# Two-layer perceiver block with attention, retention and top-two mixture of experts

A Trainium2 kernel in raw Bass, and a series of changes to it. Each change is traced through the code, then its result is given.

The kernel runs two layers over 512 tokens: cross-attention, attention or retention, and a top-two mixture of eight experts. For each expert layer the vector engine turns the routing into `meta` (tiles per expert, first tile, running end) and `rid` (the row of each token copy). The Pool queue scatters token rows into `xg`, keeps four weight slots `slot[s]` filled and gathers results from `yg`, while the sync engine loads 128-row tiles into `xrow`. The tensor, scalar and vector engines each run a loop over experts and tiles, and the scalar queue stores each finished tile into `yg`. Counting semaphores such as `slot{s}_in`, `y_evac{l}` and `y_stored{l}` order the engines, and `link` makes the vector engine wait for its own earlier instruction.

## The inputs

The reference program's inputs, by name, type and shape:

~~~text
x: float32 [8, 64, 256]
ctx_1024: float32 [8, 256, 256]
mask_BxS_ff1: float32 [8, 64]
mask_BxS2_ik0: int32 [8, 256]
L0_xattn_Ws: float32 [256, 256]
L0_xattn_W: float32 [256, 256]
L0_xattn_w: float32 [256, 1]
L0_xattn_b: float32 [1, 256]
L0_xattn_Wcw: float32 [1, 256]
L0_xattn_bcw: float32 [1]
L0_xattn_Wcb: float32 [1, 256]
L0_xattn_bcb: float32 [1]
L0_attn_W_qkv: float32 [768, 256]
L0_attn_b_qkv: float32 [768]
L0_attn_W_out: float32 [256, 256]
L0_attn_b_out: float32 [256]
L0_ffn_gate_w: float32 [256, 8]
L0_ffn_gate_b: float32 [8]
L0_ffn_w1: float32 [8, 256, 512]
L0_ffn_b1: float32 [8, 512]
L0_ffn_w2: float32 [8, 256, 512]
L0_ffn_b2: float32 [8, 512]
L0_ffn_wg: float32 [8, 512, 512]
L0_ffn_bg: float32 [8, 512]
L0_ffn_w3: float32 [8, 512, 256]
L0_ffn_b3: float32 [8, 256]
L1_xattn_ws_w: float32 [256, 4096]
L1_xattn_sa_wq: float32 [256, 256]
L1_xattn_sa_wk: float32 [256, 256]
L1_xattn_sa_wv: float32 [256, 256]
L1_xattn_qa_q: float32 [64, 256]
L1_xattn_qa_wk: float32 [256, 256]
L1_xattn_qa_wv: float32 [256, 256]
L1_xattn_mn_w: float32 [64, 256]
L1_xattn_hn_w: float32 [64, 256]
L1_attn_Wq: float32 [16, 256, 16]
L1_attn_Wk: float32 [16, 256, 16]
L1_attn_Wv: float32 [16, 256, 16]
L1_attn_gn_weight: float32 [256]
L1_attn_gn_bias: float32 [256]
L1_attn_Wout: float32 [256, 256]
L1_ffn_w_gate: float32 [256, 8]
L1_ffn_w1: float32 [8, 256, 1024]
L1_ffn_b1: float32 [8, 1024]
L1_ffn_w2: float32 [8, 1024, 256]
L1_ffn_b2: float32 [8, 256]
~~~

## The kernel

This version passes the check below. Parts that the changes do not touch are left out, as marked.

~~~python
from contextlib import ExitStack
import numpy as np
import concourse.bass as bass
from concourse import mybir
F32 = mybir.dt.float32
I32 = mybir.dt.int32
U32 = mybir.dt.uint32
ALU = mybir.AluOpType
ACT = mybir.ActivationFunctionType
AX_X = mybir.AxisListType.X
P = 128
B, S, D, T = 8, 64, 256, 256
TOK = B * S
NQ = TOK // P
KT = D // P
H, HD = 16, D // 16
HH = H // KT
STRIDE, WIN = 8, 16
NWIN = T // STRIDE
TPAD = T + STRIDE
E = 8
F0 = 512
F1 = 1024
NT_MAX = 16
NEG = -1e30
NT_ROWS = NT_MAX + 4
LN_EPS, GN_EPS, RMS_EPS = 1e-5, 1e-5, 1.1920929e-07
SLOTS = 4
W_COLS = dict(Ws=KT * D, W=KT * D, wvec=KT, bvec=KT)
C_COLS = dict(ident=P, tri=P, ones=P, gmean=P, bmean=P, pmask=2 * P, hmask=HH, decay=KT * HH * S,
              iota=E)
V_COLS = dict(qkv=KT * 3 * D, wo=KT * D, bqk=4, wcw=D, wcb=D, bcw=1, bcb=1, bv=D, bo=D,
              gw0=KT * E, gb0=E, gw1=KT * E, qawk=KT * D, qawv=KT * D, qaq=KT * P, mnw=D, hnw=D,
              gnw=KT, gnb=KT)
R_COLS = dict(rq=KT * D, rk=KT * D, rv=KT * D, ro=KT * D)
E0_COLS = dict(w1=KT * F0, w2=KT * F0, wg=4 * F0, w3=4 * D, b1=4, b2=4, bg=4, b3=D)
E1_COLS = dict(w1=KT * F1, w2=8 * D, b1=8, b2=D)
def offsets(cols):
    at, out = 0, {}
    for name, n in cols.items():
        out[name] = (at, n)
        at += n
    return out, at
W_AT, W_N = offsets(W_COLS)
C_AT, C_N = offsets(C_COLS)
V_AT, V_N = offsets(V_COLS)
R_AT, R_N = offsets(R_COLS)
E0_AT, E0_N = offsets(E0_COLS)
E1_AT, E1_N = offsets(E1_COLS)
def perceiver(nc, x_in, ctx_rows, ctx_cols, mask_in, w_in, c_in, v_in, r_in, ws_in, e0_in, e1_in, out):
    with ExitStack() as ctx:
        def sb(name, shape, dt=F32):
            return ctx.enter_context(nc.sbuf_tensor(name, shape, dt))
        sems = {}
        def sem(name):
            if name not in sems:
                sems[name] = ctx.enter_context(nc.semaphore(name))
            return sems[name]
        bank = [ctx.enter_context(nc.psum_tensor(f"bank{i}", [P, 512], F32)) for i in range(8)]
        xg = [nc.dram_tensor(f"expert_rows{l}", [NT_ROWS * P, D], F32).ap() for l in range(2)]
        yg = [nc.dram_tensor(f"expert_out{l}", [NT_ROWS * P, D], F32).ap() for l in range(2)]
        w_sb = sb("w_sb", [P, W_N])
        c_sb = sb("c_sb", [P, C_N])
        v_sb = sb("v_sb", [P, V_N])
        def W(name, *dims):
            return _view(w_sb, W_AT[name], dims)
        def C(name, *dims):
            return _view(c_sb, C_AT[name], dims)
        def V(name, *dims):
            return _view(v_sb, V_AT[name], dims)
        def R(name, *dims):
            return _view(v_sb, R_AT[name], dims)
        x = sb("x", [P, NQ, D])
        ln = sb("ln", [P, NQ, D])
        lnT = sb("lnT", [P, KT, TOK])
        bn = sb("bn", [P, NQ, 6])
        mv = sb("mv", [P, NQ, 2])
        veps = sb("veps", [P, NQ])
        mhalf = sb("mhalf", [P, 16])
        token = sb("token", [P, 1])
        rstd = sb("rstd", [P, NQ])
        zeros = sb("zeros", [P, D])
        memn = sb("memn", [P, NQ, D])
        arena_a = sb("arena_a", [P, 4 * 2048 + B * 512])
        hbuf = arena_a[:, 0:4 * 2048].rearrange("p (s g k t) -> p s g k t", s=SLOTS, g=4, k=KT)
        txt = arena_a[:, 4 * 2048:].rearrange("p (q k b t) -> p q k b t", q=NQ, k=KT, b=2)
        tmp = arena_a[:, 2 * E0_N:2 * E0_N + NQ * D].rearrange("p (q d) -> p q d", q=NQ)
        arena_s = sb("arena_s", [P, 2 * E0_N])
        slot = [arena_s[:, 0:E0_N], arena_s[:, E0_N:2 * E0_N],
                arena_a[:, 0:E0_N], arena_a[:, E0_N:2 * E0_N]]
        arena_b = sb("arena_b", [P, 11264])
        at = [0]
        def carve(n):
            a = at[0]
            at[0] += n
            assert at[0] <= 11264, at[0]
            return arena_b[:, a:a + n]
        ctxT = carve(KT * B * TPAD).rearrange("p (k b t) -> p k b t", k=KT, b=B)
        ctxN = carve(B * 2 * D).rearrange("p (b h d) -> p b h d", b=B, h=2)
        txs = carve(KT * 2 * T).rearrange("p (k b t) -> p k b t", k=KT, b=2)
        rho = carve(NQ * T).rearrange("p (q t) -> p q t", q=NQ)
        fts = carve(KT * P).rearrange("p (k f) -> p k f", k=KT)
        attT = carve(2 * P).rearrange("p (h f) -> p h f", h=2)
        at[0] = 0
        blk = carve(HH * TOK).rearrange("p (h t) -> p h t", h=HH)
        vblk = carve(B * D).rearrange("p (b g c e) -> p b g c e", b=B, g=H // 2, c=2)
        qT = carve(KT * TOK).rearrange("p (k t) -> p k t", k=KT)
        kT = carve(KT * TOK).rearrange("p (k t) -> p k t", k=KT)
# ... lines 109 to 124 left out
        wbs = sb("wbs", [P, NQ, 2])
        junk = sb("junk", [P, D])
        hmx = sb("hmx", [P, 2, HH])
        hsum = sb("hsum", [P, 2, HH])
# ... lines 129 to 137 left out
        def carve_c(*dims):
            n = int(np.prod(dims))
            a = ca[0]
            ca[0] += n
            return _view(arena_c, (a, n), dims if len(dims) > 1 else ())
# ... lines 143 to 172 left out
        block = blk_ctx
        def bc(ap, axis, n):
            a = ap.unsqueeze(axis)
            shape = list(a.shape)
            shape[axis] = n
            return a.broadcast_to(shape)
        def experts(l, slot_of, at_of):
            def view(s, name, *dims):
                a, n = at_of[name]
                return _view(slot_of[s], (a, n), dims)
            return view
        E0 = experts(0, slot, E0_AT)
        E1 = experts(1, slot, E1_AT)
        @block.sync
        def _(sp):
# ... lines 188 to 191 left out
                sp.dma_start(ctxT[:, k, :, 0:T], ctx_cols[:, k]).then_inc(sem("ctxT_in"), 16)
            sp.dma_start(ctxN, ctx_rows).then_inc(sem("ctxN_in"), 16)
            sp.dma_start(v_sb[:], v_in).then_inc(sem("v_in"), 16)
            with sp.Fori(0, NQ) as p:
                sp.wait_ge(sem("ws_used"), p)
                sp.dma_start(ws_sb[:], ws_in[bass.ds(p, 1)].rearrange("o p k d -> (o p) k d")).then_inc(sem("ws_in"), 16)
            sp.wait_ge(sem("o_mm0"), NQ)
            sp.dma_start(v_sb[:, 0:R_N], r_in).then_inc(sem("r_in"), 16)
            for l in range(2):
                sp.wait_ge(sem(f"meta{l}"), 1)
                sp.wait_ge(sem(f"scattered{l}"), 16 * 2 * NQ)
                with sp.Fori(0, 2) as half:
                    for s in range(SLOTS):
                        e = half * SLOTS + s
                        nt = sp.value_load(meta[0:1, 0, bass.ds(e, 1)], min_val=1, max_val=4)
                        first = sp.value_load(meta[0:1, 1, bass.ds(e, 1)], min_val=0, max_val=NT_MAX)
                        with sp.Fori(0, nt) as t:
                            n = first + t
                            sp.wait_ge(sem(f"row_used{l}"), n)
                            sp.dma_start(xrow[:], xg[l][bass.ds(n * P, P), :]).then_inc(sem(f"row_in{l}"), 16)
            sp.wait_ge(sem("x_done"), 1)
            sp.dma_start(out.rearrange("(q p) d -> p q d", p=P), x[:]).then_inc(sem("out_done"), 16)
            sp.wait_ge(sem("out_done"), 16)
        @block.gpsimd
        def _(pool):
            def rsqrt(k, dst, src, n):
                pool.wait_ge(sem("var_ready"), k + 1)
                pool.tensor_tensor(dst, src, mhalf[:, 0:n], ALU.pow).then_inc(sem("rstd_ready"), 1)
            passes = [0]
            def passed():
                passes[0] += 1
                pool.tensor_tensor(token[:], mhalf[:, 0:1], mhalf[:, 0:1], ALU.add).then_inc(sem("passed"), 1)
                pool.wait_ge(sem("passed"), passes[0])
            pool.memset(mhalf[:], -0.5).then_inc(sem("pool_const"), 1)
            pool.memset(zeros[:], 0.0).then_inc(sem("pool_const"), 1)
            pool.memset(ctxT[:, :, :, T:TPAD], 0.0).then_inc(sem("pool_const"), 1)
            pool.dma_start(mask_sb[:], mask_in).then_inc(sem("mask_in"), 16)
            pool.wait_ge(sem("pool_const"), 3)
            rsqrt(0, rstd[:], veps[:], NQ)
            for l in range(2):
                for rows in (xg[l], yg[l]):
                    pool.dma_start(rows.rearrange("(n p) d -> p n d", p=P),
                                   bc(zeros[:], 1, NT_ROWS)).then_inc(sem("rows_zero"), 16)
            for s in range(2):
                pool.dma_start(slot[s][:, 0:E0_N], e0_in[s]).then_inc(sem(f"slot{s}_in"), 16)
            pool.wait_ge(sem("slot_free"), SLOTS + NQ * 32)
            pool.wait_ge(sem("staged"), 2 * NQ)
            for s in range(2, SLOTS):
                pool.dma_start(slot[s][:, 0:E0_N], e0_in[s]).then_inc(sem(f"slot{s}_in"), 16)
            rsqrt(1, rstd[:], veps[:], NQ)
            pool.wait_ge(sem("x1_ready"), NQ)
            pool.memset(vblk[:], 0.0).then_inc(sem("vblk_zero"), 1)
            def route(l, k, n_in):
                rsqrt(k, rstd[:], veps[:], NQ)
                pool.wait_ge(sem("rows_zero"), 64)
                pool.wait_ge(sem("ln_ready"), 4 * (n_in + 1))
                pool.wait_ge(sem(f"rid{l}"), 1)
                for q in range(NQ):
                    for c in range(2):
                        pool.indirect_dma_start(
                            out=xg[l], out_offset=bass.IndirectOffsetOnAxis(ap=rid[:, 2 * q + c:2 * q + c + 1], axis=0),
                            in_=ln[:, q, :], in_offset=None).then_inc(sem(f"scattered{l}"), 16)
            def more_weights(l, e_in, n_cols, next_in, next_cols):
                for e in range(E):
                    s = e % SLOTS
                    end = pool.value_load(meta[0:1, 2, e:e + 1], min_val=1, max_val=NT_MAX)
                    if e + SLOTS < E:
                        pool.wait_ge(sem(f"y_evac{l}"), end)
                        passed()
                        pool.dma_start(slot[s][:, 0:n_cols], e_in[e + SLOTS]).then_inc(sem(f"slot{s}_in"), 16)
                    elif next_in is not None:
                        pool.wait_ge(sem(f"y_evac{l}"), end)
                        passed()
                        pool.dma_start(slot[s][:, 0:next_cols], next_in[s]).then_inc(sem(f"slot{s}_in"), 16)
            def gather(l):
                end = pool.value_load(meta[0:1, 2, E - 1:E], min_val=E, max_val=NT_MAX)
                pool.wait_ge(sem(f"y_stored{l}"), end * 16)
                passed()
                for q in range(NQ):
                    for c in range(2):
                        pool.indirect_dma_start(
                            out=yk[:, q, c, :], out_offset=None, in_=yg[l],
                            in_offset=bass.IndirectOffsetOnAxis(ap=rid[:, 2 * q + c:2 * q + c + 1], axis=0)
                        ).then_inc(sem(f"gathered{l}"), 16)
            route(0, 2, 2)
            pool.wait_ge(sem(f"meta0"), 1)
            rsqrt(3, rinv[:], veps[:], NQ)
            more_weights(0, e0_in, E0_N, e1_in, E1_N)
            gather(0)
            rsqrt(4, rstd[:], veps[:], NQ)
            rsqrt(5, rinv[:], veps[:], NQ)
            rsqrt(6, rstd[:], veps[:], NQ)
            pool.wait_ge(sem("x_ready"), 4)
            pool.memset(vz[:], 0.0).then_inc(sem("vz_zero"), 1)
            rsqrt(7, grs[:].rearrange("p k b -> p (k b)"), gvar[:].rearrange("p k b -> p (k b)"), KT * B)
            route(1, 8, 5)
            pool.wait_ge(sem(f"meta1"), 1)
            more_weights(1, e1_in, E1_N, None, 0)
            gather(1)
        @block.scalar
        def _(act):
            def lnT_half(k):
                act.wait_ge(sem("tr_ready"), k + 1)
                act.activation(lnT[:, 0, :], bank[0][:], ACT.Copy).then_inc(sem("lnT0_ready"), 1)
            def ffn_loop(l, tile_body):
                act.wait_ge(sem(f"meta{l}"), 1)
                with act.Fori(0, 2) as half:
                    for s in range(SLOTS):
                        e = half * SLOTS + s
                        nt = act.value_load(meta[0:1, 0, bass.ds(e, 1)], min_val=1, max_val=4)
                        first = act.value_load(meta[0:1, 1, bass.ds(e, 1)], min_val=0, max_val=NT_MAX)
                        with act.Fori(0, nt) as t:
                            tile_body(s, first + t)
# ... lines 305 to 381 left out
            def store(l, n):
                act.wait_ge(sem(f"y_evac{l}"), n + 1)
                act.dma_start(yg[l][bass.ds(n * P, P), :], yrow[:]).then_inc(sem(f"y_stored{l}"), 16)
            def tile1(s, n):
                act.wait_ge(sem("y_mm1"), n)
                for m in range(8):
                    act.wait_ge(sem("h_mm"), n * 4 + (m // 2 + 1))
                    act.activation(hT[:, m, :], bank[1 + m // 2][:, (m % 2) * P:(m % 2 + 1) * P], ACT.Gelu,
                                   bias=E1(s, "b1")[:, m:m + 1]).then_inc(sem("h_done"), 1)
                store(1, n)
            for s in range(SLOTS):
                act.wait_ge(sem(f"slot{s}_in"), 16)
            ffn_loop(0, tile0)
            for q in range(NQ):
# ... lines 396 to 413 left out
            for s in range(SLOTS):
                act.wait_ge(sem(f"slot{s}_in"), 16 * 3)
            ffn_loop(1, tile1)
        @block.tensor
        def _(pe):
            ident = C("ident")
            def ln_transpose(k, n):
                for q in range(NQ):
                    pe.wait_ge(sem("ln_ready"), 4 * n + q + 1)
                    for kt in range(KT):
                        ins = pe.transpose(bank[kt][:, q * P:(q + 1) * P], ln[:, q, kt * P:(kt + 1) * P], ident)
                ins.then_inc(sem("tr_ready"), 1)
            def project(dst, w, o, m=P):
                for kt in range(KT):
                    ins = pe.matmul(dst, w[:, kt, o:o + m], lnT[:, kt, :], start=(kt == 0), stop=(kt == KT - 1))
                return ins
            pe.wait_ge(sem("c_in"), 16)
            ln_transpose(0, 0)
            for half in ("lnT0_ready", "lnT1_ready"):
                pe.wait_ge(sem(half), 1)
            pe.wait_ge(sem("w_in"), 16)
            Wf, Ws = W("W", KT, D), W("Ws", KT, D)
# ... lines 436 to 449 left out
            for m in range(KT):
                pe.matmul(bank[2 + m][:, 0:D], zeros[:, 0:P], zeros[:], start=True, stop=False)
            pe.wait_ge(sem("wz_ready"), 1)
            with pe.Fori(0, NQ) as p:
                pe.wait_ge(sem("rho_evac"), p)
                pe.wait_ge(sem("ws_in"), (p + 1) * 16)
                for j in range(32):
                    pe.wait_ge(sem("h_tanh"), p * 32 + (j + 1))
                    for k in range(KT):
                        for g in range(4):
                            ins = pe.matmul(bank[0][32 * g:32 * g + 32, 0:T], wz[:, k, 31 - j:63 - j],
                                            hbuf[:, j % SLOTS, g, k, :], start=(j == 0 and k == 0),
                                            stop=(j == 31 and k == KT - 1))
                    ins.then_inc(sem("slot_free"), 1)
                    if j < 16:
# ... lines 465 to 470 left out
            for m in range(KT):
                ins = pe.matmul(bank[2 + m][:, 0:D], zeros[:, 0:P], zeros[:], start=False, stop=True)
            ins.then_inc(sem("sm_mm"), 1)
            pe.wait_ge(sem("ctxN_in"), 16)
# ... lines 475 to 489 left out
            ln_transpose(1, 1)
            for half in ("lnT0_ready", "lnT1_ready"):
                pe.wait_ge(sem(half), 2)
            pe.wait_ge(sem("v_in"), 16)
            qkv = V("qkv", KT, 3 * D)
# ... lines 495 to 542 left out
            def out_proj(l, w):
                pe.wait_ge(sem(f"oT_ready{l}"), 2)
                for q in range(NQ):
                    for k in range(KT):
                        ins = pe.matmul(bank[2 * l + 4 - 4 * l + q // 2][:, (q % 2) * D:(q % 2 + 1) * D],
                                        oT[:, k, q * P:(q + 1) * P], w[:, k, :], start=(k == 0), stop=(k == KT - 1))
                    ins.then_inc(sem(f"o_mm{l}"), 1)
            out_proj(0, V("wo", KT, D))
            def route(l, k, n):
                ln_transpose(k, n)
                for half in ("lnT0_ready", "lnT1_ready"):
                    pe.wait_ge(sem(half), k + 1)
                g = V(f"gw{l}", KT, E)
                for q in range(NQ):
                    for kt in range(KT):
                        ins = pe.matmul(bank[7][:, q * E:(q + 1) * E], lnT[:, kt, q * P:(q + 1) * P], g[:, kt, :],
                                        start=(kt == 0), stop=(kt == KT - 1))
                ins.then_inc(sem(f"lg_mm{l}"), 1)
                pe.wait_ge(sem(f"sel{l}"), 1)
                ones, tri = C("ones"), C("tri")
                for q in range(NQ):
                    for i in range(q + 1):
                        pe.matmul(bank[7][:, 64 + q * E:64 + (q + 1) * E], ones if i < q else tri, sel[:, i, :],
                                  start=(i == 0), stop=(i == q))
                for i in range(NQ):
                    ins = pe.matmul(bank[7][:, 128:128 + E], ones, sel[:, i, :], start=(i == 0), stop=(i == NQ - 1))
                ins.then_inc(sem(f"pos_mm{l}"), 1)
# ... lines 570 to 578 left out
                for kt in range(KT):
                    ins = pe.matmul(bank[6][:, h * D:(h + 1) * D], smT[:, kt, h * P:(h + 1) * P], qawv[:, kt, :],
                                    start=(kt == 0), stop=(kt == KT - 1))
                ins.then_inc(sem("qv_mm"), 1)
            pe.wait_ge(sem("qkT_ready"), 2)
            for kt in range(KT):
                ins = pe.matmul(bank[4][:, 0:D], qaq[:, kt, :], qkT[:, kt, :],
                                start=(kt == 0), stop=(kt == KT - 1))
            ins.then_inc(sem("ms_mm"), 1)
            pe.wait_ge(sem("mem_norm"), 1)
            for h in range(2):
                ins = pe.transpose(bank[5][:, h * P:(h + 1) * P],
                                   mpr[:, 4 * h:4 * h + 4, :].rearrange("p b n -> p (b n)"), ident)
            ins.then_inc(sem("mp_tr"), 1)
            pe.wait_ge(sem("ptm_ready"), 1)
            pe.wait_ge(sem("qv_ready"), 2)
            for q in range(NQ):
                pe.matmul(bank[2 + q // 2][:, (q % 2) * D:(q % 2 + 1) * D], ptm[:, q, :], qv[:, q // 2, :],
                          start=True, stop=True).then_inc(sem("mem_mm"), 1)
            pe.wait_ge(sem("mem_sq"), NQ)
            pe.matmul(bank[7][:, 192:192 + NQ], C("bmean"), ssq[:], start=True, stop=True).then_inc(sem("mss_mm"), 1)
            def ffn_loop(l, tile_body):
                pe.wait_ge(sem(f"meta{l}"), 1)
                with pe.Fori(0, 2) as half:
                    for s in range(SLOTS):
                        e = half * SLOTS + s
                        nt = pe.value_load(meta[0:1, 0, bass.ds(e, 1)], min_val=1, max_val=4)
                        first = pe.value_load(meta[0:1, 1, bass.ds(e, 1)], min_val=0, max_val=NT_MAX)
                        with pe.Fori(0, nt) as t:
                            n = first + t
                            pe.wait_ge(sem(f"slot{s}_in"), half * 16 + 16 * (1 + 2 * l))
                            pe.wait_ge(sem(f"row_in{l}"), n * 16 + 16)
                            pe.wait_ge(sem(f"xT_done{l}"), n)
                            for kt in range(KT):
                                ins = pe.transpose(bank[0][:, kt * P:(kt + 1) * P], xrow[:, kt * P:(kt + 1) * P], ident)
                            ins.then_inc(sem(f"row_used{l}"), 1)
                            tile_body(s, n)
            def down(l, s, n, act_sb, w, K, done):
                pe.wait_ge(sem(f"y_evac{l}"), n)
                for k in range(K):
                    pe.wait_ge(sem(done), n * K + (k + 1))
                    ins = pe.matmul(bank[7][:, 0:D], act_sb[:, k, :], w[:, k, :], start=(k == 0), stop=(k == K - 1))
                ins.then_inc(sem(f"y_mm{l}"), 1)
            def tile0(s, n):
                w1, w2, wg = E0(s, "w1", KT, F0), E0(s, "w2", KT, F0), E0(s, "wg", 4, F0)
                pe.wait_ge(sem("xT_done0"), n + 1)
                for m in range(4):
                    if m < 2:
                        pe.wait_ge(sem("z_done"), n * 4)
                    else:
                        pe.wait_ge(sem("z_done"), n * 4 + (m - 1))
                    for i, w in enumerate((w1, w2)):
                        for kt in range(KT):
                            ins = pe.matmul(bank[1 + 2 * i + m % 2][:, 0:P], w[:, kt, m * P:(m + 1) * P], xT[:, kt, :],
                                            start=(kt == 0), stop=(kt == KT - 1))
                    ins.then_inc(sem("x12_mm"), 1)
                pe.wait_ge(sem("s_done"), n * 4)
                for k in range(4):
                    pe.wait_ge(sem("z_done"), n * 4 + (k + 1))
                    for m in range(4):
                        ins = pe.matmul(bank[5 + m // 2][:, (m % 2) * P:(m % 2 + 1) * P],
                                        wg[:, k, m * P:(m + 1) * P], zT[:, k, :], start=(k == 0 and m % 2 == 0),
                                        stop=(k == 3), skip_group_check=True)
                        if k == 3 and m % 2 == 1:
                            ins.then_inc(sem("g_mm"), 1)
                down(0, s, n, sT, E0(s, "w3", 4, D), 4, "s_done")
            def tile1(s, n):
                w1 = E1(s, "w1", KT, F1)
                pe.wait_ge(sem("h_done"), n * 8)
                pe.wait_ge(sem("xT_done1"), n + 1)
                for m in range(8):
                    for kt in range(KT):
                        ins = pe.matmul(bank[1 + m // 2][:, (m % 2) * P:(m % 2 + 1) * P], w1[:, kt, m * P:(m + 1) * P],
                                        xT[:, kt, :], start=(kt == 0), stop=(kt == KT - 1))
                    if m % 2 == 1:
                        ins.then_inc(sem("h_mm"), 1)
                down(1, s, n, hT, E1(s, "w2", 8, D), 8, "h_done")
# ... lines 656 to 658 left out
            ln_transpose(3, 4)
            for half in ("lnT0_ready", "lnT1_ready"):
                pe.wait_ge(sem(half), 4)
            pe.wait_ge(sem("r_in"), 16)
            for k in range(KT):
# ... lines 664 to 683 left out
            def values1(i):
                k, q = i // NQ, i % NQ
                pe.wait_ge(sem("sc_decay"), i + 1)
                if i == 0:
                    pe.wait_ge(sem("vz_ready"), 2 * NQ)
                if q == 0 and k == 1:
                    pe.wait_ge(sem("o_evac1"), 2)
                for g in range(4):
# ... lines 692 to 715 left out
        def _(dve):
            chained = [0]
            def link(ins):
                chained[0] += 1
                ins.then_inc(sem("dve_chain"), 1)
                dve.wait_ge(sem("dve_chain"), chained[0])
# ... lines 722 to 733 left out
            def lnT_half(k):
                dve.wait_ge(sem("tr_ready"), k + 1)
                dve.tensor_copy(lnT[:, 1, :], bank[1][:]).then_inc(sem("lnT1_ready"), 1)
# ... lines 737 to 775 left out
            for q in range(NQ):
                dve.wait_ge(sem("txth_mm"), q + 1)
                for c, w in enumerate(("wcw", "wcb")):
                    dve.tensor_tensor_reduce(out=junk[:] if c else tmp[:, q, :], in0=bank[5 + q % 2][:, 0:D], in1=V(w),
                                             scale=1.0, scalar=0.0, op0=ALU.mult, op1=ALU.add,
                                             accum_out=dots[:, q, c:c + 1]).then_inc(sem("dots_ready"), 1)
# ... lines 782 to 790 left out
            def masked(l, srcT):
                def one(k):
                    if k:
                        dve.wait_ge(sem(f"sc_mm{l}"), NQ)
                    for h in range(HH):
                        ins = dve.tensor_scalar(blk[:, h, :], srcT[:, k, :], C("hmask")[:, h:h + 1], None, ALU.mult)
                    ins.then_inc(sem(f"blk_ready{l}"), 1)
                return one
# ... lines 799 to 814 left out
            def shift0(i):
                dve.wait_ge(sem("sc_mm0"), i + 1)
                sc = bank[4 + i % 2][:].rearrange("p (h m) -> p h m", h=HH)
                link(dve.tensor_reduce(hmx[:, i % 2, :], sc, AX_X, ALU.max))
                if i >= 2:
                    dve.wait_ge(sem("pr_tr"), i - 1)
                dve.tensor_tensor(pr[:, i % 2, :].rearrange("p (h m) -> p h m", h=HH), sc,
                                  bc(hmx[:, i % 2, :], 2, S), ALU.subtract).then_inc(sem("sc_shift"), 1)
            def norm0(i):
                dve.wait_ge(sem("sc_exp"), i + 1)
                v = pr[:, i % 2, :].rearrange("p (h m) -> p h m", h=HH)
                link(dve.tensor_reduce(hsum[:, i % 2, :], v, AX_X, ALU.add))
                link(dve.reciprocal(hinv[:, i % 2, :], hsum[:, i % 2, :]))
                dve.tensor_tensor(v, v, bc(hinv[:, i % 2, :], 2, S), ALU.mult).then_inc(sem("sc_norm"), 1)
            shift0(0)
            for i in range(1, 2 * NQ):
# ... lines 831 to 835 left out
            def add_out(l, bias, n):
                if bias is not None:
                    for q in range(NQ):
                        ins = dve.tensor_tensor(x[:, q, :], x[:, q, :], bias, ALU.add)
                    link(ins)
                for q in range(NQ):
                    dve.wait_ge(sem(f"o_mm{l}"), 2 * (q // 2) + 2)
                    ins = dve.tensor_tensor(x[:, q, :], bank[4 - 2 * l + q // 2][:, (q % 2) * D:(q % 2 + 1) * D],
                                            x[:, q, :], ALU.add)
                link(ins)
            add_out(0, V("bo"), 0)
            def route(l, k, n, kt_):
                layer_norm(k, n)
                lnT_half(kt_)
                dve.wait_ge(sem(f"lg_mm{l}"), 1)
                lg_ps = bank[7][:, 0:NQ * E].rearrange("p (q e) -> p q e", q=NQ)
                if l == 0:
                    link(dve.tensor_tensor(lg[:], lg_ps, bc(V("gb0"), 1, NQ), ALU.add))
                else:
                    link(dve.tensor_copy(lg[:], lg_ps))
                for q in range(NQ):
                    ins = dve.max(top[:, q, :], lg[:, q, :])
                link(ins)
                for q in range(NQ):
                    ins = dve.max_index(topi[:, q, :], top[:, q, :], lg[:, q, :])
                link(ins)
                dve.tensor_tensor(gd[:], top[:, :, 1], top[:, :, 0], ALU.subtract).then_inc(sem(f"gd_ready{l}"), 1)
                link(dve.tensor_copy(topf[:], topi[:, :, 0:2]))
                iota = bc(bc(C("iota"), 1, 2), 1, NQ)
                link(dve.tensor_tensor(oh[:], iota, bc(topf[:], 3, E), ALU.is_equal))
                dve.tensor_tensor(sel[:], oh[:, :, 0, :], oh[:, :, 1, :], ALU.add).then_inc(sem(f"sel{l}"), 1)
                dve.wait_ge(sem(f"ge_ready{l}"), 1)
                link(dve.tensor_scalar(gden[:], ge[:], 1.0, None, ALU.add))
                link(dve.reciprocal(gw[:, :, 0], gden[:]))
                link(dve.tensor_tensor(gw[:, :, 1], ge[:], gw[:, :, 0], ALU.mult))
                dve.wait_ge(sem(f"pos_mm{l}"), 1)
                cnt = bank[7][:, 128:128 + E]
                link(dve.tensor_scalar(ntf[:, 0, :], cnt, float(P), 1.0, ALU.is_gt, ALU.add))
                for t in (2, 3):
                    link(dve.scalar_tensor_tensor(out=ntf[:, 0, :], in0=cnt, scalar=float(t * P), in1=ntf[:, 0, :],
                                                  op0=ALU.is_gt, op1=ALU.add))
                link(dve.tensor_tensor_scan(ntf[:, 2, :], C("ones")[:, 0:E], ntf[:, 0, :], 0.0, ALU.mult, ALU.add))
                link(dve.tensor_tensor(ntf[:, 1, :], ntf[:, 2, :], ntf[:, 0, :], ALU.subtract))
                pos = bank[7][:, 64:64 + NQ * E].rearrange("p (q e) -> p q e", q=NQ)
                link(dve.scalar_tensor_tensor(out=rowf[:], in0=bc(ntf[:, 1, :], 1, NQ), scalar=float(P), in1=pos,
                                              op0=ALU.mult, op1=ALU.add))
                link(dve.tensor_tensor(ohr[:], oh[:], bc(rowf[:], 2, 2), ALU.mult))
                link(dve.tensor_reduce(ridf[:], ohr[:], AX_X, ALU.add))
                dve.tensor_copy(rid[:], ridf[:].rearrange("p q k -> p (q k)")).then_inc(sem(f"rid{l}"), 1)
                dve.tensor_copy(meta[:], ntf[:]).then_inc(sem(f"meta{l}"), 1)
# ... lines 886 to 888 left out
            link(dve.tensor_reduce(mmx[:], ms, AX_X, ALU.max))
            dve.tensor_tensor(mpr[:], ms, bc(mmx[:], 2, NWIN), ALU.subtract).then_inc(sem("mem_shift"), 1)
            dve.wait_ge(sem("mem_exp"), 1)
            link(dve.tensor_reduce(msum[:], mpr[:], AX_X, ALU.add))
            link(dve.reciprocal(mmx[:], msum[:]))
            dve.tensor_tensor(mpr[:], mpr[:], bc(mmx[:], 2, NWIN), ALU.mult).then_inc(sem("mem_norm"), 1)
            dve.wait_ge(sem("mp_tr"), 1)
            pmask = C("pmask", 2, P)
# ... lines 897 to 907 left out
            def ffn_loop(l, tile_body, b_of):
                dve.wait_ge(sem(f"meta{l}"), 1)
                with dve.Fori(0, 2) as half:
                    for s in range(SLOTS):
                        e = half * SLOTS + s
                        nt = dve.value_load(meta[0:1, 0, bass.ds(e, 1)], min_val=1, max_val=4)
                        first = dve.value_load(meta[0:1, 1, bass.ds(e, 1)], min_val=0, max_val=NT_MAX)
                        with dve.Fori(0, nt) as t:
                            n = first + t
                            dve.wait_ge(sem(f"row_used{l}"), n + 1)
                            dve.tensor_copy(xT[:].rearrange("p k t -> p (k t)"), bank[0][:, 0:KT * P])\
                               .then_inc(sem(f"xT_done{l}"), 1)
                            tile_body(s, n)
                            dve.wait_ge(sem(f"y_mm{l}"), n + 1)
                            dve.wait_ge(sem(f"y_stored{l}"), n * 16)
                            dve.tensor_tensor(yrow[:], bank[7][:, 0:D], b_of(s), ALU.add).then_inc(sem(f"y_evac{l}"), 1)
            def tile0(s, n):
                dve.wait_ge(sem("g_mm"), n * 2)
                for m in range(4):
                    dve.wait_ge(sem("x1_done"), n * 4 + (m + 1))
                    dve.scalar_tensor_tensor(out=zT[:, m, :], in0=bank[3 + m % 2][:, 0:P],
                                             scalar=E0(s, "b2")[:, m:m + 1], in1=hT[:, m, :], op0=ALU.add,
                                             op1=ALU.mult).then_inc(sem("z_done"), 1)
            ffn_loop(0, tile0, lambda s: E0(s, "b3"))
            def combine(l, done):
                for q in range(NQ):
                    for c in range(2):
                        ins = dve.scalar_tensor_tensor(out=x[:, q, :], in0=yk[:, q, c, :], scalar=gw[:, q, c:c + 1],
                                                       in1=x[:, q, :], op0=ALU.mult, op1=ALU.add)
                        if done and q == NQ - 1 and c:
                            ins.then_inc(sem("x_done"), 1)
                        else:
                            link(ins)
            dve.wait_ge(sem("gathered0"), 16 * 2 * NQ)
            combine(0, False)
            layer_norm(4, 3)
            dve.wait_ge(sem("ln_ready"), 16)
            dve.wait_ge(sem("memn_ready"), 1)
            for q in range(NQ):
                dve.tensor_tensor(ln[:, q, :], ln[:, q, :], memn[:, q, :], ALU.add).then_inc(sem("h2_ready"), 1)
            dve.wait_ge(sem("hss_mm"), 1)
            dve.tensor_scalar(veps[:], bank[7][:, 192:192 + NQ], RMS_EPS, None, ALU.add).then_inc(sem("var_ready"), 1)
            dve.wait_ge(sem("rstd_ready"), 6)
            for q in range(NQ):
                ins = dve.scalar_tensor_tensor(out=tmp[:, q, :], in0=ln[:, q, :], scalar=rinv[:, q:q + 1],
                                               in1=V("hnw"), op0=ALU.mult, op1=ALU.mult)
            link(ins)
            for q in range(NQ):
                dve.tensor_tensor(x[:, q, :], x[:, q, :], tmp[:, q, :], ALU.add).then_inc(sem("x_ready"), 1)
            dve.wait_ge(sem("x_ready"), 4)
            layer_norm(6, 4)
            lnT_half(3)
            for k in range(KT):
                dve.wait_ge(sem("q_mm1"), k + 1)
                ins = dve.tensor_copy(qT[:, k, :], bank[2 + k][:])
            link(ins)
            mask1 = masked(1, qT)
            mask1(0)
            def decay(i):
                k = i // NQ
                dve.wait_ge(sem("sc_mm1"), i + 1)
                if i >= 2:
                    dve.wait_ge(sem("pv_tile1"), i - 1)
                dve.tensor_tensor(pr[:, i % 2, :], bank[4 + i % 2][:], C("decay", KT, HH * S)[:, k, :], ALU.mult)\
                   .then_inc(sem("sc_decay"), 1)
            def evac_o1(k):
                dve.wait_ge(sem("pv_tile1"), NQ * (k + 1))
                for b2 in range(2):
                    dst = oT[:, k, :].rearrange("p (q b s) -> p q b s", q=NQ, b=2)[:, :, b2, :]
                    dve.tensor_copy(dst, bank[6 + b2][:, 0:NQ * S].rearrange("p (q s) -> p q s", q=NQ))\
                       .then_inc(sem("o_evac1"), 1)
            for i in range(2 * NQ):
                if i == NQ:
                    mask1(1)
                decay(i)
                if i == NQ:
                    evac_o1(0)
            evac_o1(1)
            dve.wait_ge(sem("o_evac1"), 4)
            o4 = oT[:].rearrange("p k (b s) -> p (k b) s", b=B)
            dve.tensor_reduce(gstat[:].rearrange("p k b -> p (k b)"), o4, AX_X, ALU.add).then_inc(sem("gsum_ready"), 1)
            dve.wait_ge(sem("gm_mm"), 1)
            link(dve.tensor_tensor(o4, o4, bc(bank[7][:, 256:272], 2, S), ALU.subtract))
            sq = tmp.rearrange("p q d -> p (q d)").rearrange("p (n s) -> p n s", s=S)
            link(dve.tensor_tensor(sq, o4, o4, ALU.mult))
            dve.tensor_reduce(gstat[:].rearrange("p k b -> p (k b)"), sq, AX_X, ALU.add).then_inc(sem("gsum_ready"), 1)
            dve.wait_ge(sem("gm_mm"), 2)
            dve.tensor_scalar(gvar[:].rearrange("p k b -> p (k b)"), bank[7][:, 288:304], GN_EPS, None, ALU.add)\
               .then_inc(sem("var_ready"), 1)
            dve.wait_ge(sem("rstd_ready"), 8)
            link(dve.tensor_tensor(gsc[:], grs[:], bc(V("gnw"), 2, B), ALU.mult))
            link(dve.tensor_tensor(o4, o4, bc(gsc[:].rearrange("p k b -> p (k b)"), 2, S), ALU.mult))
            for k in range(KT):
                dve.tensor_scalar(oT[:, k, :], oT[:, k, :], V("gnb")[:, k:k + 1], None, ALU.add)\
                   .then_inc(sem("oT_ready1"), 1)
            add_out(1, None, 1)
            route(1, 8, 5, 4)
            ffn_loop(1, lambda s, n: None, lambda s: E1(s, "b2"))
            dve.wait_ge(sem("gathered1"), 16 * 2 * NQ)
            combine(1, True)
def _view(t, at, dims):
    a, n = at
    v = t[:, a:a + n]
    if not dims:
        return v
    if len(dims) == 2:
        return v.rearrange("p (a b) -> p a b", a=dims[0])
    return v.rearrange("p (a b c) -> p a b c", a=dims[0], b=dims[1])
def _evac_prT(act, sem, prT, bank, i):
    act.wait_ge(sem("pr_tr"), i + 1)
    if i >= 2:
        act.wait_ge(sem("pv_tile0"), i - 1)
    act.activation(prT[:, i % 2, :], bank[0][:], ACT.Copy).then_inc(sem("prT_ready"), 1)
def kernel(**inputs):
    import concourse.bacc as _bacc
    from concourse.bass_utils import run_bass_kernel_spmd as _run
    arrays = layout({k: np.asarray(v) for k, v in inputs.items()})
    nc = _bacc.Bacc("TRN2", target_bir_lowering=False, num_devices=1)
    args = [nc.dram_tensor(n, a.shape, mybir.dt.from_np(a.dtype), kind="ExternalInput").ap()
            for n, a in arrays.items()]
    out = nc.dram_tensor("out_dram", (TOK, D), F32, kind="ExternalOutput").ap()
    perceiver(nc, *args, out)
    r = _run(nc, [arrays], core_ids=[0])
    return r.results[0]["out_dram"].reshape(B, S, D)
def layout(i):
    def rows(w):
        k = w.shape[0] // P
        return w.reshape(k, P, -1).transpose(1, 0, 2).reshape(P, -1)
    def col(v):
        return v.reshape(-1, P).T
    def wide(v):
        return np.broadcast_to(v.reshape(1, -1), (P, v.size))
    def pack(parts, cols):
        a = np.concatenate([parts[n] for n in cols], axis=-1)
        return np.ascontiguousarray(a)
# ... lines 1043 to 1047 left out
    decay = np.tile(power.transpose(1, 0, 2).reshape(S, -1), (2, 1))
    f = np.float32
    consts = dict(
# ... lines 1051 to 1055 left out
        iota=np.tile(np.arange(E, dtype=f), (P, 1)))
    w = dict(Ws=rows(i["L0_xattn_Ws"]), W=rows(i["L0_xattn_W"]), wvec=col(i["L0_xattn_w"]), bvec=col(i["L0_xattn_b"]))
    heads = lambda a: rows(a.transpose(1, 0, 2).reshape(D, D))
    v = dict(
        qkv=rows(i["L0_attn_W_qkv"].T), wo=rows(i["L0_attn_W_out"].T), bqk=col(i["L0_attn_b_qkv"][0:2 * D]),
        wcw=wide(i["L0_xattn_Wcw"]), wcb=wide(i["L0_xattn_Wcb"]), bcw=wide(i["L0_xattn_bcw"]),
        bcb=wide(i["L0_xattn_bcb"]), bv=wide(i["L0_attn_b_qkv"][2 * D:]), bo=wide(i["L0_attn_b_out"]),
        gw0=rows(i["L0_ffn_gate_w"]), gb0=wide(i["L0_ffn_gate_b"]), gw1=rows(i["L1_ffn_w_gate"]),
        qawk=rows(i["L1_xattn_qa_wk"].T), qawv=rows(i["L1_xattn_qa_wv"].T), qaq=rows(np.tile(i["L1_xattn_qa_q"].T, (1, 2))),
        mnw=np.tile(i["L1_xattn_mn_w"], (2, 1)), hnw=np.tile(i["L1_xattn_hn_w"], (2, 1)),
        gnw=col(i["L1_attn_gn_weight"]), gnb=col(i["L1_attn_gn_bias"]))
    r = dict(rq=heads(i["L1_attn_Wq"]), rk=heads(i["L1_attn_Wk"]), rv=heads(i["L1_attn_Wv"]),
             ro=rows(i["L1_attn_Wout"]))
    def erows(a):
        return np.stack([rows(a[e]) for e in range(E)])
    def ecol(a):
        return np.stack([col(a[e]) for e in range(E)])
    def ewide(a):
        return np.stack([wide(a[e]) for e in range(E)])
# ... lines 1075 to 1087 left out
~~~

## The check

Each version is built for the chip and then run in the instruction-level simulator with its race detector on. The run must end, and the outputs must be finite and agree with the reference within bounds. A version can fail by a data race (a PSUM bank conflict among them), a semaphore race, a deadlock, NaN or inf, wrong values, a read of memory that it has not written, or a refusal by the build. The simulator fills memory that was never written with NaN and refuses most reads of bytes that still belong to an earlier tile.

## Change 1, to the kernel above

~~~diff
--- before.py
+++ after.py
@@ -77,7 +77,6 @@
         mv = sb("mv", [P, NQ, 2])
         veps = sb("veps", [P, NQ])
         mhalf = sb("mhalf", [P, 16])
-        token = sb("token", [P, 1])
         rstd = sb("rstd", [P, NQ])
         zeros = sb("zeros", [P, D])
         memn = sb("memn", [P, NQ, D])
@@ -217,11 +216,6 @@
             def rsqrt(k, dst, src, n):
                 pool.wait_ge(sem("var_ready"), k + 1)
                 pool.tensor_tensor(dst, src, mhalf[:, 0:n], ALU.pow).then_inc(sem("rstd_ready"), 1)
-            passes = [0]
-            def passed():
-                passes[0] += 1
-                pool.tensor_tensor(token[:], mhalf[:, 0:1], mhalf[:, 0:1], ALU.add).then_inc(sem("passed"), 1)
-                pool.wait_ge(sem("passed"), passes[0])
             pool.memset(mhalf[:], -0.5).then_inc(sem("pool_const"), 1)
             pool.memset(zeros[:], 0.0).then_inc(sem("pool_const"), 1)
             pool.memset(ctxT[:, :, :, T:TPAD], 0.0).then_inc(sem("pool_const"), 1)
@@ -257,16 +251,13 @@
                     end = pool.value_load(meta[0:1, 2, e:e + 1], min_val=1, max_val=NT_MAX)
                     if e + SLOTS < E:
                         pool.wait_ge(sem(f"y_evac{l}"), end)
-                        passed()
                         pool.dma_start(slot[s][:, 0:n_cols], e_in[e + SLOTS]).then_inc(sem(f"slot{s}_in"), 16)
                     elif next_in is not None:
                         pool.wait_ge(sem(f"y_evac{l}"), end)
-                        passed()
                         pool.dma_start(slot[s][:, 0:next_cols], next_in[s]).then_inc(sem(f"slot{s}_in"), 16)
             def gather(l):
                 end = pool.value_load(meta[0:1, 2, E - 1:E], min_val=E, max_val=NT_MAX)
                 pool.wait_ge(sem(f"y_stored{l}"), end * 16)
-                passed()
                 for q in range(NQ):
                     for c in range(2):
                         pool.indirect_dma_start(
@@ -604,9 +595,9 @@
                         e = half * SLOTS + s
                         nt = pe.value_load(meta[0:1, 0, bass.ds(e, 1)], min_val=1, max_val=4)
                         first = pe.value_load(meta[0:1, 1, bass.ds(e, 1)], min_val=0, max_val=NT_MAX)
+                        pe.wait_ge(sem(f"slot{s}_in"), half * 16 + 16 * (1 + 2 * l))
                         with pe.Fori(0, nt) as t:
                             n = first + t
-                            pe.wait_ge(sem(f"slot{s}_in"), half * 16 + 16 * (1 + 2 * l))
                             pe.wait_ge(sem(f"row_in{l}"), n * 16 + 16)
                             pe.wait_ge(sem(f"xT_done{l}"), n)
                             for kt in range(KT):
@@ -1005,6 +996,7 @@
             ffn_loop(1, lambda s, n: None, lambda s: E1(s, "b2"))
             dve.wait_ge(sem("gathered1"), 16 * 2 * NQ)
             combine(1, True)
+            dve.tensor_copy(junk[:, 0:1], x[:, 0, 0:1]).then_inc(sem("x_done"), 1)
 def _view(t, at, dims):
     a, n = at
     v = t[:, a:a + n]
~~~

The change removes `token` and `passed()` from the Pool queue, moves the tensor engine's `slot{s}_in` wait in front of the tile loop, and adds a final copy into `junk` that also increments `x_done`. Two things are to be checked: whether `y_evac{l}` and `y_stored{l}` alone order the DMAs into `slot[s]` and `yk`, and whether `x_done` at 1 implies every write to `x` has completed.

`more_weights` reads `end` from row 2 of `meta`, the inclusive running sum of tiles, so `y_evac{l}` reaches it only after the last tile of expert `e`. The add that raises it reads `b_of(s)` and has waited for `y_mm{l}`, which sits on the tile's last `down` matmul; matmuls complete in program order. `gather` waits for `end * 16` over all tiles, and each `store` adds 16. `y_stored1` needs `y_evac1`, raised after the linked `combine(0, False)` has read `yk`.

`passed()` touched only `token` and `mhalf`. The Trainium skill's page "DMA: Bandwidth & Descriptors" states that a semaphore wait happens on the issuing sequencer before dispatch, so the two counts alone hold the DMAs back. The tensor engine's hoisted wait keeps its value, and `nt` is at least 1.

`combine(1, True)` writes `x` eight times, and the first seven updates wait in `link` for their own increments. The eighth raises `x_done`; the copy stands behind it on a strict FIFO engine. The value 1 is therefore the eighth update's, with all eight writes complete.

Verdict: it passes the check.

Result: the version passed the check.

## Change 2, on top of change 1

~~~diff
--- before.py
+++ after.py
@@ -925,8 +925,9 @@
                     for c in range(2):
                         ins = dve.scalar_tensor_tensor(out=x[:, q, :], in0=yk[:, q, c, :], scalar=gw[:, q, c:c + 1],
                                                        in1=x[:, q, :], op0=ALU.mult, op1=ALU.add)
-                        if done and q == NQ - 1 and c:
-                            ins.then_inc(sem("x_done"), 1)
+                        if done:
+                            ins.then_inc(sem("x_ready"), 1)
+                            dve.wait_ge(sem("x_ready"), 2 * q + c + 1)
                         else:
                             link(ins)
             dve.wait_ge(sem("gathered0"), 16 * 2 * NQ)
~~~

The change makes the final `combine` increment `x_ready` after each update of `x` and wait on it, leaving `x_done` to the closing copy into `junk`. Two things are to be checked: whether each `x_ready` value waited for in `combine` is reached only after the update just issued completes, and whether `x_done` is raised only after every write to `x` completes.

`x_ready` is incremented four times before layer 1's retention, by the four adds of `tmp[:, q, :]` into `x`, and the vector engine has already waited for 4. It therefore stands at 4 when `combine(1, True)` starts. The eight updates then wait for `2 * q + c + 1`, that is 1 to 8, while their own increments take the count from 4 to 12. Waits 1 to 4 pass at once, and every later wait passes four updates early.

With `done` true the `link` call is skipped, so these waits are the only semaphore order between the updates. The update for `q` 0, `c` 1 takes `x[:, 0, :]` as `in1`, the bytes that the `c` 0 update has just been issued to write. The Trainium skill's page "VectorE: DVE Perf Modes" states that a same-engine read after a write is not safe without a semaphore, even on this in-order engine.

`x_done` is raised by the copy, queued behind all eight updates on a strict FIFO. That comes too late for the accumulation into `x`, which already reads unsynchronized data.

Verdict: it fails with a data race.

Result: the version failed with a data race.

~~~text
RaceCondition: Single-core race (core 0)
READ(x) without proper synchronization with prior op WRITE(x) which is DVE instruction #1458, but this READ is only synchronized with DVE instructions through #1457.
Prior Instruction I-5105 : DVE TensorScalarPtr wait:S[gathered1]>=128 out=[dt.float32@x_set:[[1024, 128], [1, 256]]] in=[dt.float32@arena_b_set:[[11264, 128], [1, 256]], dt.float32@gw_set:[[8, 128], [1, 1]], dt.float32@x_set:[[1024, 128], [1, 256]]] op0=AluOpType.mult reverse0=False op1=AluOpType.add reverse1=False apply_transpose=False is_tensor_scalar_addr=False is_scalar_tensor_tensor=True is_tensor_tensor_scan=False negate_second_output=False  update:S[x_ready]++1
[cut]
~~~

## Change 3, to the kernel above

~~~diff
--- before.py
+++ after.py
@@ -229,9 +229,8 @@
             pool.wait_ge(sem("pool_const"), 3)
             rsqrt(0, rstd[:], veps[:], NQ)
             for l in range(2):
-                for rows in (xg[l], yg[l]):
-                    pool.dma_start(rows.rearrange("(n p) d -> p n d", p=P),
-                                   bc(zeros[:], 1, NT_ROWS)).then_inc(sem("rows_zero"), 16)
+                pool.dma_start(xg[l][0:NT_MAX * P, :].rearrange("(n p) d -> p n d", p=P),
+                               bc(zeros[:], 1, NT_MAX)).then_inc(sem("xg_zero"), 16)
             for s in range(2):
                 pool.dma_start(slot[s][:, 0:E0_N], e0_in[s]).then_inc(sem(f"slot{s}_in"), 16)
             pool.wait_ge(sem("slot_free"), SLOTS + NQ * 32)
@@ -243,7 +242,7 @@
             pool.memset(vblk[:], 0.0).then_inc(sem("vblk_zero"), 1)
             def route(l, k, n_in):
                 rsqrt(k, rstd[:], veps[:], NQ)
-                pool.wait_ge(sem("rows_zero"), 64)
+                pool.wait_ge(sem("xg_zero"), 32)
                 pool.wait_ge(sem("ln_ready"), 4 * (n_in + 1))
                 pool.wait_ge(sem(f"rid{l}"), 1)
                 for q in range(NQ):
@@ -257,7 +256,6 @@
                     end = pool.value_load(meta[0:1, 2, e:e + 1], min_val=1, max_val=NT_MAX)
                     if e + SLOTS < E:
                         pool.wait_ge(sem(f"y_evac{l}"), end)
-                        passed()
                         pool.dma_start(slot[s][:, 0:n_cols], e_in[e + SLOTS]).then_inc(sem(f"slot{s}_in"), 16)
                     elif next_in is not None:
                         pool.wait_ge(sem(f"y_evac{l}"), end)
~~~

The change zeroes only the first `NT_MAX * P` rows of each `xg`, leaves `yg` unzeroed, counts the zeroing in `xg_zero`, and removes one `passed()` call in `more_weights`. Two things are to be checked: whether every `yg` row that `gather` reads has been stored first, and whether the wait on `y_evac{l}` orders the refill of `slot[s]` after all reads of the old weights.

`gather` indexes `yg` by `rid`, 128 times the expert's first tile plus the token's position in it. An expert gets one tile plus one for each of 128, 256 and 384 that `cnt` exceeds, so `rid` stays below 128 times the last `end`. Each `store` writes a whole 128-row tile and adds 16 to `y_stored{l}`, and `gather` waits for `end * 16`. Every row it reads is stored. The `xg` zeroing covers 16 tiles, while 1024 choices over eight experts need at most 15; its two DMAs bring `xg_zero` to 32.

`y_evac{l}` reaches `end` when the add for the expert's last tile, itself a reader of `slot[s]`, completes. That add waits for `y_mm{l}` on the last `down` matmul. The Trainium skill's page "TensorE: Matmul & The Clock Gate" states that matmuls complete in program order, so earlier weight reads are over. Before it the tensor engine waited for four `z_done`, which cover `b2`, or eight `h_done`, which cover `b1`. The Pool sequencer holds the refill until then. Each remaining `passed()` counts its own increment.

Verdict: it passes the check.

Result: the version passed the check.

## Change 4, to the kernel above

~~~diff
--- before.py
+++ after.py
@@ -604,9 +604,9 @@
                         e = half * SLOTS + s
                         nt = pe.value_load(meta[0:1, 0, bass.ds(e, 1)], min_val=1, max_val=4)
                         first = pe.value_load(meta[0:1, 1, bass.ds(e, 1)], min_val=0, max_val=NT_MAX)
+                        pe.wait_ge(sem(f"slot{s}_in"), half * 16 + 16 * (1 + 2 * l))
                         with pe.Fori(0, nt) as t:
                             n = first + t
-                            pe.wait_ge(sem(f"slot{s}_in"), half * 16 + 16 * (1 + 2 * l))
                             pe.wait_ge(sem(f"row_in{l}"), n * 16 + 16)
                             pe.wait_ge(sem(f"xT_done{l}"), n)
                             for kt in range(KT):
~~~

The change moves the tensor engine's wait on `slot{s}_in` in `ffn_loop` from inside the tile loop to just before it, once per expert. Two things are to be checked: whether `slot[s]` keeps the awaited weights until the expert's last tile has used them, and whether the scalar and vector engines' bias reads from `slot[s]` stay ordered after its load.

The loads into a slot bring `slot{s}_in` to 16, 32, 48 and 64. The moved wait asks for 16 and 32 in layer 0, and for 48 and 64 in layer 1, and the count never falls. `more_weights` overwrites `slot[s]` only once `y_evac{l}` reaches `end`, the running tile count through the expert held there. The vector engine raises `y_evac{l}` once per tile, after `y_mm{l}` at `n + 1` from that tile's last `down` matmul. While a tile of the expert is unfinished, the count is below `end`, so one wait covers all its tiles.

`ntf` row 0 starts at 1, so every expert has at least one trip, and the wait still precedes the first `pe.transpose` of the expert. The transposes raise `row_used{l}`, which the vector engine awaits at `n + 1` before it reads `b2` or `b_of(s)`. `tile1` on the scalar engine reads `b1` after `h_mm`, and the increments of `x12_mm` and `h_mm` all stand behind the same wait. The bias reads therefore keep their order after the load.

Verdict: it passes the check.

Result: the version passed the check.
